# A change to a kernel

A Trainium2 kernel in raw Bass. Each change is traced through the code before it is run; then its result is given, and at the end why.

## The inputs

From the reference program:

~~~python
kernel_name = 'mk_seq_postln_d1_jaxref_r8_9094c1'
~~~

The reference program's inputs, by name, type and shape:

~~~text
L0_attn_x: float32 [2, 512, 512]
L0_attn_in_proj_w: float32 [18560, 512]
L0_attn_conv_w: float32 [10240, 1, 4]
L0_attn_conv_b: float32 [10240]
L0_attn_dt_bias: float32 [128]
L0_attn_A_log: float32 [128]
L0_attn_D: float32 [128]
L0_attn_norm_w: float32 [8192]
L0_attn_out_proj_w: float32 [512, 8192]
L0_ffn_lora_A: float32 [8, 16, 512]
L0_ffn_lora_B: float32 [8, 512, 16]
L0_ffn_W: float32 [512, 512]
L0_ffn_bias: float32 [512]
L0_ffn_lora_weights: float32 [8]
~~~

## The kernel

This version passes the check below. Parts that the changes do not touch are left out, as marked.

~~~python
import concourse.bass as bass
from concourse import mybir
from contextlib import ExitStack
F32 = mybir.dt.float32
F32R = mybir.dt.float32r
ALU = mybir.AluOpType
ACT = mybir.ActivationFunctionType
AX = mybir.AxisListType
P = 128
BATCH, SEQ, HID = 2, 512, 512
TOK = BATCH * SEQ
KC = HID // P
HEADS, HD, NST, GROUPS, TAPS = 128, 64, 128, 8, 4
INTER = HEADS * HD
CHUNKS = TOK // P
CPB = CHUNKS // BATCH
UNITS = 2 * GROUPS
UH = HEADS // UNITS
UT = UH * HD // P
GW = INTER // GROUPS
EPS = 1e-5
TILE_GATE, TILE_HS, TILE_B, TILE_C, TILE_DT = 0, INTER // P, 2 * INTER // P, 2 * INTER // P + GROUPS, 2 * INTER // P + 2 * GROUPS
WORK = [
    [[("G1", 0, (1,)), ("G1", 1, (1,))], [("G1", 2, (1,)), ("G1", 3, (1,))], [("H", 0, (0, 1))], [("H", 1, (0, 1))],
     [("H", 2, (0, 1))], [("H", 3, (0, 1))], [("G0", 0, (0,)), ("G0", 1, (0,))], [("G0", 2, (0,)), ("G0", 3, (0,))]],
    [[("G1", 0, (1,)), ("G1", 1, (1,))], [("G1", 2, (1,)), ("G1", 3, (1,)), ("B", 0, (0, 1))],
     [("C", 0, (0, 1))], [("H", 0, (0, 1))], [("H", 1, (0, 1))], [("H", 2, (0, 1)), ("G0", 0, (0,))],
     [("H", 3, (0, 1)), ("G0", 1, (0,))], [("G0", 2, (0,)), ("G0", 3, (0,))]],
]
FIRST = [("DT", 0, (0, 1)), ("B", 0, (0, 1)), ("G0", 0, (0,)), ("C", 0, (0, 1)), ("G0", 1, (0,)), ("H", 0, (0, 1)),
         ("H", 1, (0, 1)), ("H", 2, (0, 1)), ("H", 3, (0, 1)), ("G0", 2, (0,)), ("G0", 3, (0,))]
class Tile:
    def __init__(self, kind, j, batches, n, item, e):
        self.kind, self.j, self.batches, self.n, self.item, self.e = kind, j, batches, n, item, e
def _tiles(work, e):
    out, n, item = [], 0, 0
    for step_e, chunk, (kind, j, batches) in work:
        out.append((step_e, chunk, Tile(kind, j, batches, n, item, step_e)))
        n, item = n + 1, item + len(batches)
    return out, n, item
_pro, PRE_TILES, PRE_ITEMS = _tiles([(1, 7, w) for w in FIRST], 1)
PROLOGUE = [t for _, _, t in _pro]
_all, GRP_TILES, GRP_ITEMS = _tiles([(e, c, w) for e in range(2) for c in range(8) for w in WORK[e][c]], 0)
STEP_TILES = [[[t for te, tc, t in _all if (te, tc) == (e, c)] for c in range(8)] for e in range(2)]
LOOP_TILES = [t for _, _, t in _all]
BANKS = 3
assert PRE_ITEMS % BANKS == 0 and GRP_ITEMS % BANKS == 0 and GRP_TILES % 2 == 0
WO_LOADS = {STEP_TILES[0][4][0].n: (0, 1, (0, 1, 2, 3)), STEP_TILES[1][4][0].n: (1, 0, (0, 1)), 2: (0, 0, (2, 3))}
def wait(eng, sem, value):
    if not (isinstance(value, int) and value <= 0):
        eng.wait_ge(sem, value)
def bcast(ap, at, n):
    dims = [list(d) for d in ap.ap]
    return bass.AP(tensor=ap.tensor, offset=ap.offset, ap=dims[:at] + [[0, n]] + dims[at:])
def mixer_ffn_kernel(nc, x_t, x_tok, w_t, unit_chan, group_chan, dt_bias, a_log, wo_t,
                     ffn_w, lora_a, lora_b, lora_w, ffn_bias, eye, upper, out):
    ctx = ExitStack()
    with ctx:
        def sb(name, shape, dt=F32):
            return ctx.enter_context(nc.sbuf_tensor(name, shape, dt))
        def sem(name):
            return ctx.enter_context(nc.semaphore(name))
        def pair(name):
            return [sem(f"{name}{i}") for i in range(2)]
        acum_d = nc.dram_tensor("acum_d", (CHUNKS, HEADS, P), F32, kind="Internal").ap()
        eacum_d = nc.dram_tensor("eacum_d", (CHUNKS, 2, HEADS // 2, P), F32, kind="Internal").ap()
        elast_d = nc.dram_tensor("elast_d", (HEADS, CHUNKS), F32, kind="Internal").ap()
        tok_d = nc.dram_tensor("tok_d", (P, UNITS, 3 * CHUNKS * UH), F32, kind="Internal").ap()
# ... lines 69 to 87 left out
        ysq = sb("ysq", [P, UT, P])
        g_hi, g_lo = sb("g_hi", [P, UT, P], F32R), sb("g_lo", [P, UT, P], F32R)
        state = sb("state", [P, UH, HD])
        acc = sb("acc", [P, CHUNKS, HID])
        half = sb("half", [P, CHUNKS, HID])
        sqs = sb("sqs", [P, CHUNKS, P])
# ... lines 94 to 98 left out
        ones = sb("ones", [P, 1])
# ... lines 100 to 103 left out
        stats = sb("stats", [P, 2, 6])
        mv = sb("mv", [P, 2, 2])
        var_eps = sb("var_eps", [P, 2, CHUNKS])
        rstd = sb("rstd", [P, 2, CHUNKS])
# ... lines 108 to 113 left out
        proj = [ctx.enter_context(nc.psum_tensor(f"proj{i}", [P, SEQ], F32)) for i in range(BANKS)]
        p_hid = ctx.enter_context(nc.psum_tensor("p_hid", [P, UH, HD], F32))
        p_yd = ctx.enter_context(nc.psum_tensor("p_yd", [P, UT, P], F32))
        p_st = ctx.enter_context(nc.psum_tensor("p_st", [P, 512], F32))
        p_out = ctx.enter_context(nc.psum_tensor("p_out", [P, HID], F32))
        p_misc = ctx.enter_context(nc.psum_tensor("p_misc", [P, 512], F32))
# ... lines 120 to 136 left out
        gated, ghi_ready, glo_ready, sq_ready, sqs_ready = sem("gated"), sem("ghi_ready"), sem("glo_ready"), sem("sq_ready"), sem("sqs_ready")
# ... lines 138 to 140 left out
        var_ready, var_taken, rs_ready = sem("var_ready"), sem("var_taken"), sem("rs_ready")
# ... lines 142 to 145 left out
        bn_done, ln_stats, ln_rstd = pair("bn_done"), pair("ln_stats"), pair("ln_rstd")
# ... lines 147 to 150 left out
        ln_turned, yt_copied, ffn_out, ffn_sum = sem("ln_turned"), sem("yt_copied"), sem("ffn_out"), sem("ffn_sum")
# ... lines 152 to 154 left out
            "p (u q c h) -> p u q c h", u=UNITS, q=3, c=CHUNKS)
        ffn_ops = hs[:, 0, :, :].rearrange("p a b -> p (a b)")
        ffn_w_sb = ffn_ops[:, 0:KC * HID].rearrange("p (k n) -> p k n", k=KC)
        lora_a_sb = ffn_ops[:, KC * HID:(KC + 1) * HID]
        lora_b_sb = ffn_ops[:, (KC + 1) * HID:(KC + 2) * HID]
        bias_sb = ffn_ops[:, (KC + 2) * HID:(KC + 3) * HID]
        last_sqs = lambda t: bT[:, t * P:(t + 1) * P]
        yT = lambda t: raw[:, t % 2, :].rearrange("p (k l) -> p k l", k=KC)
        G = GROUPS - 1
        FFN_BANK = lambda t: proj[1 + t % 2][:]
        block = ctx.enter_context(nc.Block())
        def step(g, e, c):
            return g * 16 + (8 * e + c)
        def carried(g, e, c):
            return g * 12 + (6 * e + 3 * (c // CPB) + c % CPB)
        def updates(g, e, c):
            return g * 12 + (6 * e + 3 * (c // CPB) + min(c % CPB + 1, 3))
        def bslot(c):
            return c - c // CPB
        def decays(g, e, c):
            return g * 8 + (4 * e + 2 * (c // CPB) + min(c % CPB, 2))
        def after(e, c):
            return (0, e, c + 1) if c < 7 else ((0, 1, 0) if e == 0 else (1, 0, 0))
        def ahead(e, c, n):
            k = 8 * e + c + n
            return k // 16, k % 16 // 8, k % 8
        def dslot(c):
            return 0 if c % 2 else 1 + c // 2 % 2
        def decay_round(g, e, c):
            return 8 * g + (4 * e + c // 2 + 1) if c % 2 else 4 * g + (2 * e + c // 4 + 1)
        def tile_n(g, t):
            return t.n if g is None else g * GRP_TILES + (PRE_TILES + t.n)
        def item_n(g, t, i):
            return t.item + i if g is None else g * GRP_ITEMS + (PRE_ITEMS + t.item + i)
        def bank(t, i):
            return (t.item + i) % BANKS
        def bank_use(g, t, i):
            k = (t.item + i) // BANKS + 1
            return k if g is None else g * (GRP_ITEMS // BANKS) + (PRE_ITEMS // BANKS + k)
        def conv_n(g, t, i):
            if g is None:
                return sum(2 for s in PROLOGUE if s.kind in "BCH" and s.n < t.n) + i + 1
            before = sum(2 for s in LOOP_TILES if s.kind in "BCH" and s.n < t.n)
            return g * (2 * (2 * UT + 2)) + (2 * (UT + 2) + before + i + 1)
        def unit_of(g, t):
            if g is None:
                return 0
            return 2 * g + (t.e if t.kind == "G1" else t.e + 1)
        def uslot_of(t):
            return t.e if t.kind == "G1" else 1 - t.e
        def wslot(g, t):
            return (t.n if g is None else PRE_TILES + t.n) % 2
        def tiles_of(e, c, last):
            return [t for t in STEP_TILES[e][c] if not (last and e == 1 and t.kind != "G1")]
        def split_after(e, c, i, last):
            n = STEP_TILES[e][c][i].n + 2
            off, t = divmod(n, GRP_TILES)
            t = LOOP_TILES[t]
            if last and (off or (t.e == 1 and t.kind != "G1")):
                return None
            return off, t
        def groups(body):
            for g in range(GROUPS):
                body(g, g == GROUPS - 1)
        def raw_round(g, t):
            return t.n // 2 + 1 if g is None else g * (GRP_TILES // 2) + ((PRE_TILES + t.n) // 2 + 1)
        def wo_src(j):
            return wo_raw[:, j, :] if j < 2 else c_new[:, (j - 2) * HID:(j - 1) * HID]
        def chan_count(g, t):
            if g is None:
                return 16
            return 48 * g + (32 if t.e == 0 else 80)
        def free_w(eng, g, t):
            seq = PROLOGUE if g is None else LOOP_TILES
            k = t.n - 2
            if k >= 0:
                eng.wait_ge(proj_ready, item_n(g, seq[k], len(seq[k].batches) - 1) + 1)
            elif g is not None:
                if g == 0:
                    p = PROLOGUE[k]
                    eng.wait_ge(proj_ready, item_n(None, p, len(p.batches) - 1) + 1)
                else:
                    p = LOOP_TILES[k]
                    eng.wait_ge(proj_ready, item_n(g - 1, p, len(p.batches) - 1) + 1)
        def load_unit(q, u, slot):
            q.dma_start(tok[:, slot].rearrange("p a b c -> p (a b c)"),
                         tok_d[:, bass.ds(u, 1), :].rearrange("p o n -> p (o n)")).then_inc(unit_loaded[slot], 16)
            load_elast(q, u, slot)
        def load_elast(q, u, slot):
            src = elast_d[bass.ds(u * UH, UH), :].rearrange("a b -> (a b)")
            q.dma_start(elast[:, slot].rearrange("p a b -> p (a b)"),
                         bass.AP(tensor=src.tensor, offset=src.offset, ap=[[0, P], [1, UH * CHUNKS]])).then_inc(unit_loaded[slot], 16)
        def load_channels(q, u, slot):
            q.dma_start(uch[:, slot, :], unit_chan[bass.ds(u, 1)].rearrange("o p n -> p (o n)")).then_inc(unit_loaded[slot], 16)
        def load_group(q, g):
            q.dma_start(gch[:].rearrange("p a b -> p (a b)"),
                         group_chan[bass.ds(g, 1)].rearrange("o p n -> p (o n)")).then_inc(group_loaded, 16)
        def load_decay(q, g, e, c):
            wait(q, yd_ready, step(g, e, c) - (1 if c % 2 else 3))
            src = acum_d[c, (2 * g + e) * UH:(2 * g + e + 1) * UH, :]
            q.dma_start(decay[:, dslot(c)].rearrange("p a b -> p (a b)"),
                        bass.AP(tensor=src.tensor, offset=src.offset, ap=[[0, P], [1, UH * P]])).then_inc(decay_loaded[dslot(c)], 16)
        def load_eac(q, g, e, c):
            wait(q, dh_ready, 0 if step(g, e, c) == 1 else step(g, e, c))
            for h2 in range(2):
                src = eacum_d[c, h2, (2 * g + e) * UT:(2 * g + e + 1) * UT, :]
                q.dma_start(eac[h2 * HD:(h2 + 1) * HD].rearrange("p a b -> p (a b)"),
                             bass.AP(tensor=src.tensor, offset=src.offset,
                                     ap=[[0, HD], [1, UT * P]])).then_inc(eac_loaded, 16)
        @block.sync
        def _(sp):
            def load_w(g, t):
                n = tile_n(g, t) - 1
                if g is None and t.n < 2:
                    n = 0
                wait(sp, w_hi_ready, n)
                wait(sp, w_lo_ready, n)
                sp.dma_start(raw[:, wslot(g, t), :], w_src(g, t)).then_inc(raw_loaded[wslot(g, t)], 16)
            def load_wo(g, e, j):
                n = (2 * g + (e - 1)) * UT + (j + 1)
                wait(sp, wo_hi_ready, n)
                wait(sp, wo_lo_ready, n)
                sp.dma_start(wo_src(j), wo_t[bass.ds((2 * g + e) * UT + j, 1)].rearrange("o p n -> p (o n)")
                             ).then_inc(wo_loaded[j], 16)
            def w_src(g, t):
                if t.kind == "DT":
                    at = TILE_DT
                elif t.kind in "BC":
                    at = {"B": TILE_B, "C": TILE_C}[t.kind] + (0 if g is None else g + 1)
                else:
                    at = (TILE_HS if t.kind == "H" else TILE_GATE) + unit_of(g, t) * UT + t.j
                return w_t[bass.ds(at, 1)].rearrange("o p n -> p (o n)")
# ... lines 287 to 323 left out
            def load_tile(g, t, last):
                if last and t.e == 1 and t.kind != "G1":
                    return
                load_w(g, t)
                if t.n in WO_LOADS:
                    off, we, js = WO_LOADS[t.n]
                    if not (last and off) and (g + off, we) != (0, 0):
                        for j in js:
                            load_wo(g + off, we, j)
# ... lines 333 to 361 left out
            for t in range(CHUNKS):
                if t < CHUNKS - 1:
                    sp.wait_ge(normed, t + 1)
                else:
                    sp.wait_ge(last_normed, 1)
                sp.dma_start(out[t], acc[:, t, :]).then_inc(stored, 16)
            sp.wait_ge(stored, 16 * CHUNKS)
        @block.tensor
        def _(pe):
            def project(g, t):
                n = tile_n(g, t)
                ws = wslot(g, t)
                pe.wait_ge(w_hi_ready, n + 1)
                pe.wait_ge(w_lo_ready, n + 1)
                for i, b in enumerate(t.batches):
                    dst = proj[bank(t, i)]
                    wait(pe, proj_free[bank(t, i)], bank_use(g, t, i) - 1)
                    cols = slice(b * SEQ, (b + 1) * SEQ)
                    for k in range(KC):
                        if t.kind == "DT":
                            pe.wait_ge(x_lo_ready, KC * i + k + 1)
                        nc.tensor.matmul(dst[:], w_hi[:, ws, k, :], x_hi[:, k, cols], start=(k == 0), stop=False)
                        nc.tensor.matmul(dst[:], w_hi[:, ws, k, :], x_lo[:, k, cols], start=False, stop=False)
                        mm = nc.tensor.matmul(dst[:], w_lo[:, ws, k, :], x_hi[:, k, cols], start=False, stop=(k == KC - 1))
                    mm.then_inc(proj_ready, 1)
            def front(g, e, c):
                u = 2 * g + e
                wait(pe, xdt_ready, step(g, e, c))
                if c == 0 or c == CPB:
                    pe.wait_ge(hs_ready, 8 * u + (8 if c else 7 if u else 4))
                for j in range(UT):
                    mm = nc.tensor.transpose(p_hid[:, 2 * j:2 * j + 2, :].rearrange("p a b -> p (a b)"),
                                             hs[:, e, j, c * P:(c + 1) * P], ident[:])
                mm.then_inc(hid_ready, 1)
                if e == 0:
                    if c % CPB == 0:
# ... lines 398 to 403 left out
                    if c % CPB != CPB - 1:
                        mm = nc.tensor.transpose(p_misc[:, P:2 * P], bT[:, cols], ident[:])
                    mm.then_inc(cb_ready, 1)
            def project_out(g, e, c):
                s = step(g, e, c)
# ... lines 409 to 423 left out
                for j in range(UT):
                    nc.tensor.matmul(p_out[:], g_hi[:, j, :], wo_hi[:, j, :], start=(j == 0), stop=False)
                    nc.tensor.matmul(p_out[:], g_hi[:, j, :], wo_lo[:, j, :], start=False, stop=False)
                    mm = nc.tensor.matmul(p_out[:], g_lo[:, j, :], wo_hi[:, j, :], start=False, stop=(j == UT - 1))
                mm.then_inc(out_ready, 1)
            def carried_out(g, e, c):
                pe.wait_ge(state_ready, updates(g, e, c - 1))
                for j in range(UT):
                    mm = nc.tensor.matmul(p_st[:, j * P:(j + 1) * P],
                                          state[:, 2 * j:2 * j + 2, :].rearrange("p a b -> p (a b)"),
                                          cT[:, c * P:(c + 1) * P], start=True, stop=True)
                mm.then_inc(yoff_ready, 1)
            def norm_sum(g, c, last):
                pe.wait_ge(sqs_ready, step(g, 1, c) + 1)
                pe.wait_ge(cb_taken, 8 * g + (8 if c < 6 or last else c + 3))
                wait(pe, var_taken, 8 * g + c)
                if last:
                    nc.tensor.matmul(p_misc[:, 2 * P:2 * P + 1], sqs[:, c, :], ones[:], start=True, stop=False)
                mm = nc.tensor.matmul(p_misc[:, 2 * P:2 * P + 1], last_sqs(c) if last else sqs[:, c, :], ones[:], start=not last, stop=True)
                mm.then_inc(var_ready, 1)
            def to_tokens(n, src):
                banks = [p_hid[:].rearrange("p a b -> p (a b)"), p_yd[:].rearrange("p a b -> p (a b)")]
                for h in range(2):
                    if n == 2:
                        pe.wait_ge(dt_turned, h + 1)
                    else:
                        wait(pe, tok_laid, n + h - 3)
                    for i in range(4):
                        mm = nc.tensor.transpose(banks[h][:, i * P:(i + 1) * P], src[:, (4 * h + i) * P:(4 * h + i + 1) * P], ident[:])
                    mm.then_inc(pe_pre, 1)
            def fold_lora(k):
                if k == 0:
                    pe.wait_ge(ffn_loaded, 80)
                    pe.wait_ge(coef_ready, 1)
                    for tile in LOOP_TILES:
                        if tile.kind == "G1" and tile.e == 1:
                            pe.wait_ge(proj_free[bank(tile, 0)], bank_use(G, tile, 0))
                wait(pe, w_folded, k - 1)
                nc.tensor.matmul(FFN_BANK(k), lora_a_sb[:, k * P:(k + 1) * P], lora_b_sb, start=True, stop=False)
                nc.tensor.matmul(FFN_BANK(k)[:, k * P:(k + 1) * P], ident[:], ident[:], start=False, stop=True).then_inc(lora_ready, 1)
            def turn(t):
                pe.wait_ge(centred, t + 1)
                wait(pe, yt_copied, t)
                for k in range(KC):
                    mm = nc.tensor.transpose(proj[0][:, k * P:(k + 1) * P], acc[:, t, k * P:(k + 1) * P], ident[:])
                mm.then_inc(ln_turned, 1)
            def ffn(t):
                pe.wait_ge(w_folded, KC)
                wait(pe, ffn_sum, t - 1)
                pe.wait_ge(yt_copied, t + 1)
                for k in range(KC):
                    mm = nc.tensor.matmul(FFN_BANK(t), yT(t)[:, k, :], ffn_w_sb[:, k, :], start=(k == 0), stop=(k == KC - 1))
                mm.then_inc(ffn_out, 1)
            def running_sums():
                for h, psum in enumerate((p_st, p_out)):
                    pe.wait_ge(dt_turned, h + 1)
                    for i in range(4):
                        c = 4 * h + i
                        mm = nc.tensor.matmul(psum[:, i * P:(i + 1) * P], sc[1][:, c * P:(c + 1) * P], tri[:], start=True, stop=True)
                    mm.then_inc(summed, 1)
            for t in PROLOGUE[:5]:
                project(None, t)
            pe.wait_ge(cst_loaded, 64)
# ... lines 487 to 502 left out
            def body(g, last):
                for e in range(2):
                    for c in range(8):
                        s = step(g, e, c)
                        todo = list(tiles_of(e, c, last))
                        ffn_step = last and e == 1
                        if c % CPB and not (ffn_step and c > 1):
                            carried_out(g, e, c)
                        if todo:
                            project(g, todo.pop(0))
                        if e == 1 and c > 1:
                            norm_sum(g, c - 2, last)
                        elif e == 0 and c < 2 and not (g == 0):
                            norm_sum(g - 1, 6 + c, False)
                        pe.wait_ge(xdt_ready, s + 1)
                        pe.wait_ge(mix_ready, s + 1)
                        wait(pe, y_ready, s)
                        for h in range(UH):
                            mm = nc.tensor.matmul(p_yd[(h % 2) * HD:(h % 2 + 1) * HD, h // 2, :],
                                                  xdt[:, h, :], decay[:, dslot(c), h, :], start=True, stop=True)
                        mm.then_inc(yd_ready, 1)
                        off, ne, ncn = after(e, c)
                        if not (last and off):
                            front(g + off, ne, ncn)
                        if c % CPB != CPB - 1:
# ... lines 528 to 531 left out
                            nc.tensor.matmul(p_st[:], b_hi[:, bslot(c), :], xl, start=False, stop=False)
                            nc.tensor.matmul(p_st[:], b_lo[:, bslot(c), :], xh, start=False, stop=True).then_inc(st_ready, 1)
                        if ffn_step and c >= 4:
                            ffn(c - 4)
# ... lines 536 to 560 left out
                            fold_lora(2)
                            fold_lora(3)
            groups(body)
            turn(5)
            ffn(4)
            project_out(G, 1, 7)
            norm_sum(G, 7, True)
            turn(6)
            ffn(5)
            ffn(6)
            turn(7)
            ffn(7)
        @block.scalar
        def _(act):
            def split_hi(g, t):
                s = wslot(g, t)
                act.wait_ge(raw_loaded[s], 16 * raw_round(g, t))
                free_w(act, g, t)
                nc.scalar.activation(w_hi[:, s].rearrange("p a b -> p (a b)"), raw[:, s, :], ACT.Copy).then_inc(w_hi_ready, 1)
            def drain_proj(g, t, items=(0, 1)):
                for i, b in enumerate(t.batches):
# ... lines 582 to 595 left out
                    else:
                        k = "BC".index(t.kind)
                        if t.kind == "C":
                            wait(act, c_ready, 0 if g is None else 2 * g + 2)
                            wait(act, wo_lo_ready, 0 if g is None else (2 * g + 2) * UT)
                        dst, w, bias = (bT, c_new)[k][:, cols], gch[:, k, 3:4], gch[:, k, 4:5]
                        act.wait_ge(group_loaded, 16 if g is None else 16 * g + 32)
                    nc.scalar.activation(dst, src, ACT.Identity, scale=w, bias=bias).then_inc(tap3_done, 1)
            def silus(g, tiles, items=(0, 1)):
                for t in tiles:
                    for i, b in enumerate(t.batches):
# ... lines 607 to 613 left out
                        elif t.kind == "B":
                            nc.scalar.activation(bT[:, cols], bT[:, cols], ACT.Silu).then_inc(b_ready, 1)
                        else:
                            nc.scalar.activation(cT[:, cols], c_new[:, cols], ACT.Silu).then_inc(c_ready, 1)
            def lookahead(g, e, c, i, last):
                nxt = split_after(e, c, i, last)
                if nxt:
                    split_hi(g + nxt[0], nxt[1])
            def wo_split_hi(g, e, js):
                for j in js:
                    act.wait_ge(wo_loaded[j], 32 * g + 16 * (e + 1))
                    wait(act, out_ready, step(g, e, 0))
                    nc.scalar.activation(wo_hi[:, j, :], wo_src(j), ACT.Identity,
                                         scale=norm_w(e, j)).then_inc(wo_hi_ready, 1)
            def centre(t):
                act.wait_ge(mean_ready, t + 1)
                nc.scalar.activation(acc[:, t, :], acc[:, t, :], ACT.Identity, bias=minus_mean[:, 0, t:t + 1]).then_inc(centred, 1)
            def normalize(t):
                act.wait_ge(shift_ready, t + 1)
                nc.scalar.activation(acc[:, t, :], acc[:, t, :], ACT.Identity, scale=rstd[:, 1, t:t + 1],
                                     bias=shift[:, t:t + 1]).then_inc(normed, 1)
            def copy_turned(t):
                act.wait_ge(ln_turned, t + 1)
                wait(act, ffn_out, t - 1)
                nc.scalar.activation(yT(t), proj[0][:].rearrange("p (k l) -> p k l", k=KC),
                                     ACT.Copy).then_inc(yt_copied, 1)
            def gaps(g, e, c):
                act.wait_ge(decay_loaded[dslot(c)], 16 * decay_round(g, e, c))
                if c == 0 and not (2 * g + e == 0):
                    act.wait_ge(unit_loaded[e], 48 * g + 32)
                for h in range(UH):
                    ins = nc.scalar.activation(decay[:, dslot(c), h, :], decay[:, dslot(c), h, :], ACT.Relu, scale=-1.0,
                                               bias=tok[:, e, 0, c, h:h + 1])
                ins.then_inc(gap_ready, 1)
            def high_gated(s):
                wait(act, out_ready, s)
                nc.scalar.activation(g_hi[:].rearrange("p a b -> p (a b)"), y[:].rearrange("p a b -> p (a b)"),
                                     ACT.Copy).then_inc(ghi_ready, 1)
            def save_half(g, c):
                act.wait_ge(out_ready, step(g, 0, c) + 1)
                wait(act, out_added, 8 * g - 7 + c)
                nc.scalar.activation(half[:, c, :], p_out[:], ACT.Copy).then_inc(half_saved, 1)
            def exps(c):
                nc.scalar.activation(decay[:, dslot(c)], decay[:, dslot(c)], ACT.Exp, scale=-1.0).then_inc(exp_ready, 1)
            def lay_tokens(n, q):
                banks = [p_hid[:].rearrange("p a b -> p (a b)"), p_yd[:].rearrange("p a b -> p (a b)")]
                for h in range(2):
                    act.wait_ge(pe_pre, 2 * n + h + 1)
                    nc.scalar.activation(tok_all[:, :, q, 4 * h:4 * h + 4, :].rearrange("p u c h -> p c u h"),
                                         banks[h].rearrange("p (c u h) -> p c u h", c=4, u=UNITS),
                                         ACT.Copy).then_inc(tok_laid, 1)
# ... lines 665 to 684 left out
            act.wait_ge(pool_pre, 1)
            nc.scalar.activation(sc[3], sc[2], ACT.Identity, bias=ones[:]).then_inc(act_pre, 1)
            drain_proj(None, PROLOGUE[1], (1,))
            act.wait_ge(act_pre, 3)
# ... lines 689 to 730 left out
            def body(g, last):
                for e in range(2):
                    for c in range(8):
# ... lines 734 to 748 left out
                                gaps(g + o3, e3, c3)
                        else:
                            gaps(g, e, c + 1)
                            act.wait_ge(gap_ready, s + (2 if last and o2 else 3))
                            exps(c + 1)
                            if not (last and o2):
                                exps(c2)
                        late = c == 1 or (last and e == 1)
                        act.wait_ge(gated, s + 1)
                        wait(act, sqs_ready, s)
                        nc.scalar.activation(ysq[:], y[:], ACT.Square).then_inc(sq_ready, 1)
                        if not late:
                            high_gated(s)
                        if e == 0 and c > 1:
                            save_half(g, c - 1)
                        elif e == 1 and c == 0:
                            save_half(g, 7)
                        if c == 0 and (g, e) != (0, 0):
                            wo_split_hi(g, e, (0, 1))
# ... lines 768 to 795 left out
        def _(pool):
            def split_lo(g, t):
                s = wslot(g, t)
                pool.wait_ge(w_hi_ready, tile_n(g, t) + 1)
                nc.gpsimd.tensor_tensor(w_lo[:, s].rearrange("p a b -> p (a b)"), raw[:, s, :],
                                        w_hi[:, s].rearrange("p a b -> p (a b)").bitcast(F32), ALU.subtract).then_inc(w_lo_ready, 1)
            def split_both(g, t):
                s = wslot(g, t)
                pool.wait_ge(raw_loaded[s], 16 * raw_round(g, t))
                free_w(pool, g, t)
                nc.gpsimd.tensor_copy(w_hi[:, s].rearrange("p a b -> p (a b)"), raw[:, s, :]).then_inc(w_hi_ready, 1)
                split_lo(g, t)
            def decay_hidden(g, e, c):
                if c % CPB == CPB - 1:
                    return
                pool.wait_ge(xdt_ready, step(g, e, c) + 1)
                wait(pool, st_ready, updates(g, e, c) - 1)
                n = updates(g, e, c)
                nc.gpsimd.tensor_tensor(xd[:], xdt[:], bcast(tok[:, e, 2, c, :], 2, HD), ALU.mult).then_inc(xd_scaled, 1)
                pool.wait_ge(xd_scaled, n)
                nc.gpsimd.tensor_copy(xd_hi[:], xd[:]).then_inc(xdhi_ready, 1)
                pool.wait_ge(xdhi_ready, n)
                nc.gpsimd.tensor_tensor(xd_lo[:], xd[:], xd_hi[:].bitcast(F32), ALU.subtract).then_inc(xd_ready, 1)
            def skip(g, e, c):
                if c == 0 or c == CPB:
                    u = 2 * g + e
                    pool.wait_ge(hs_ready, 8 * u + (8 if c else 7 if u else 4))
                nc.gpsimd.tensor_tensor(dh[:], hs[:, e, :, c * P:(c + 1) * P], bcast(d_skip(e), 2, P), ALU.mult
                                        ).then_inc(dskip_done if c % CPB else dh_ready, 1)
# ... lines 825 to 892 left out
            def inv_rms(g, c):
                pool.wait_ge(var_taken, 8 * g + c + 1)
                nc.gpsimd.tensor_tensor(rs[:, c:c + 1], var[:, c:c + 1], minus_half[:], ALU.pow).then_inc(rs_ready, 1)
            def lagged_rms(g, e, c):
                if e == 1 and c > 1:
                    inv_rms(g, c - 2)
                elif e == 0 and c < 2 and not (g == 0):
                    inv_rms(g - 1, 6 + c)
            def rstd_of(w, t):
                pool.wait_ge(ln_stats[w], t + 1)
                nc.gpsimd.tensor_tensor(rstd[:, w, t:t + 1], var_eps[:, w, t:t + 1], minus_half[:], ALU.pow).then_inc(ln_rstd[w], 1)
            def shift_of(t):
                pool.wait_ge(ln_rstd[1], t + 1)
                nc.gpsimd.tensor_tensor(shift[:, t:t + 1], minus_mean[:, 1, t:t + 1], rstd[:, 1, t:t + 1], ALU.mult).then_inc(shift_ready, 1)
# ... lines 907 to 921 left out
        def _(dve):
# ... lines 923 to 935 left out
            def conv(g, t):
                for i in range(len(t.batches)):
                    for shift in (1, 2, 3):
                        tap(g, t, i, shift)
# ... lines 940 to 954 left out
            def mix(g, e, c):
                dve.wait_ge(exp_ready, step(g, e, c) + 1)
                dve.wait_ge(cb_taken, 8 * g + (c + 1 if e == 0 else 8))
                nc.vector.tensor_tensor(decay[:, dslot(c)], decay[:, dslot(c)], bcast(cb[:, c, :], 1, UH), ALU.mult).then_inc(mix_ready, 1)
            def add_out(g, c):
                dve.wait_ge(out_ready, step(g, 1, c) + 1)
                dve.wait_ge(half_saved, 8 * g + c + 1)
                nc.vector.tensor_tensor(half[:, c, :], half[:, c, :], p_out[:], ALU.add).then_inc(out_summed, 1)
            def take_var(g, c):
                dve.wait_ge(var_ready, 8 * g + c + 1)
                wait(dve, rs_ready, 8 * g + c)
                nc.vector.tensor_scalar(var[:, c:c + 1], p_misc[:, 2 * P:2 * P + 1], 1.0 / GW, EPS, ALU.mult, ALU.add).then_inc(var_taken, 1)
            def wo_split_lo(g, e, js):
                for j in js:
                    dve.wait_ge(wo_hi_ready, (2 * g + e) * UT + (j + 1))
                    nc.vector.scalar_tensor_tensor(out=wo_lo[:, j, :], in0=wo_src(j), scalar=norm_w(e, j),
                                                   in1=wo_hi[:, j, :].bitcast(F32), op0=ALU.mult, op1=ALU.subtract).then_inc(wo_lo_ready, 1)
            def low_gated(s):
                dve.wait_ge(ghi_ready, s + 1)
                nc.vector.tensor_tensor(g_lo[:].rearrange("p a b -> p (a b)"), y[:].rearrange("p a b -> p (a b)"),
                                        g_hi[:].rearrange("p a b -> p (a b)").bitcast(F32), ALU.subtract).then_inc(glo_ready, 1)
            def scale_off(g, e, c):
                dve.wait_ge(yoff_ready, carried(g, e, c))
                dve.wait_ge(eac_loaded, 32 * carried(g, e, c))
                nc.vector.tensor_tensor(eac[:], p_st[:].rearrange("p (a b) -> p a b", a=UT), eac[:],
                                        ALU.mult).then_inc(yoff_scaled, 1)
            def add_normed(g, c):
                dve.wait_ge(rs_ready, 8 * g + c + 1)
                dve.wait_ge(out_summed, 8 * g + c + 1)
                wait(dve, out_added, 8 * g + c)
                nc.vector.scalar_tensor_tensor(out=acc[:, c, :], in0=half[:, c, :], scalar=rs[:, c:c + 1], in1=acc[:, c, :],
                                               op0=ALU.mult, op1=ALU.add).then_inc(out_added, 1)
            def ln_stats_1(w, t):
                if w == 0:
                    dve.wait_ge(out_added, 8 * G + t + 1)
                else:
                    dve.wait_ge(ffn_sum, t + 1)
                nc.vector.bn_stats(stats[:, w, :], acc[:, t, :]).then_inc(bn_done[w], 1)
            def ln_stats_2(w, t):
                dve.wait_ge(bn_done[w], 2 * t + 1)
                nc.vector.bn_aggr(mv[:, w, :], stats[:, w, :]).then_inc(bn_done[w], 1)
            def ln_stats_3(w, t):
                dve.wait_ge(bn_done[w], 2 * t + 2)
                mean = nc.vector.tensor_scalar(minus_mean[:, w, t:t + 1], mv[:, w, 0:1], -1.0, None, ALU.mult)
                if w == 0:
                    mean.then_inc(mean_ready, 1)
                nc.vector.tensor_scalar(var_eps[:, w, t:t + 1], mv[:, w, 1:2], EPS, None, ALU.add).then_inc(ln_stats[w], 1)
            def ln_begin(w, t):
                ln_stats_1(w, t)
                ln_stats_2(w, t)
                ln_stats_3(w, t)
            def add_ffn(t):
                dve.wait_ge(ffn_out, t + 1)
                dve.wait_ge(ln_rstd[0], t + 1)
                nc.vector.scalar_tensor_tensor(out=acc[:, t, :], in0=FFN_BANK(t), scalar=rstd[:, 0, t:t + 1], in1=bias_sb,
                                               op0=ALU.mult, op1=ALU.add).then_inc(ffn_sum, 1)
            def fold_weight(k):
                dve.wait_ge(lora_ready, k + 1)
                nc.vector.tensor_tensor(ffn_w_sb[:, k, :], ffn_w_sb[:, k, :], FFN_BANK(k), ALU.add).then_inc(w_folded, 1)
            count = [0]
            def chain(ins):
                count[0] += 1
                ins.then_inc(dve_pre, 1)
                dve.wait_ge(dve_pre, count[0])
            pre_taps = iter([(t, i, shift) for t in PROLOGUE if t.kind in "BCH" for i in range(BATCH) for shift in (1, 2, 3)])
            def taps(n):
                for _ in range(n):
                    tap(None, *next(pre_taps))
            for b in range(BATCH):
                for k in range(KC):
                    cols = slice(b * SEQ, (b + 1) * SEQ)
                    dve.wait_ge(x_hi_ready, KC * b + k + 1)
                    nc.vector.tensor_tensor(x_lo[:, k, cols], x_raw[:, k, cols], x_hi[:, k, cols].bitcast(F32),
                                            ALU.subtract).then_inc(x_lo_ready, 1)
# ... lines 1029 to 1040 left out
            for h, psum in enumerate((p_st, p_out)):
                dve.wait_ge(summed, h + 1)
                nc.vector.tensor_scalar(sc[2][:, h * SEQ:(h + 1) * SEQ], psum[:], small[:, 2:3], -1.0, ALU.mult,
                                        ALU.mult).then_inc(scanned, 1)
            taps(21)
            front(0, 0, 0)
            mix(0, 0, 0)
            wo_split_lo(0, 0, (0, 1))
            def body(g, last):
                for e in range(2):
                    for c in range(8):
# ... lines 1052 to 1067 left out
                            take_var(g - 1, 6 + c)
                        if c == 1 and (g, e) != (0, 0):
                            wo_split_lo(g, e, (1, 2, 3))
                        dve.wait_ge(yd_ready, s + 1)
                        dve.wait_ge(dh_ready, s + 1)
                        wait(dve, ghi_ready, s)
                        wait(dve, sq_ready, s)
                        wait(dve, glo_ready, s)
                        nc.vector.tensor_tensor(y[:], p_yd[:], dh[:], ALU.add).then_inc(y_ready, 1)
                        if e == 1 and 1 < c < 7:
                            take_var(g, c - 2)
                        if c % CPB != CPB - 1:
                            dve.wait_ge(st_ready, updates(g, e, c))
                            pst = p_st[:].rearrange("p (a b) -> p a b", a=UH)
                            if c % CPB:
                                dve.wait_ge(state_decayed, decays(g, e, c))
                                nc.vector.tensor_tensor(state[:], state[:], pst, ALU.add).then_inc(state_ready, 1)
                            else:
                                nc.vector.tensor_copy(state[:], pst).then_inc(state_ready, 1)
# ... lines 1087 to 1104 left out
                                add_normed(g - 1, 7)
                        lns = [(w, c - (2, 5)[w]) for w in range(2) if ffn_step and c >= (2, 5)[w]]
                        if ffn_step and c in (1, 2, 4, 5, 6):
                            scale_off(g, e, c + 1)
                        if ffn_step and c == 7:
                            ln_begin(0, 5)
                            lns = lns[1:]
                        for ln in lns:
                            ln_stats_1(*ln)
                        dve.wait_ge(sq_ready, s + 1)
                        sq_view = ysq[:].rearrange("p a b -> p b a")
                        if e == 0:
                            wait(dve, var_ready, 8 * g - 7 + c)
                            nc.vector.tensor_reduce(sqs[:, c, :], sq_view, AX.X, ALU.add).then_inc(sqs_ready, 1)
                        elif last:
                            for ln in lns:
                                ln_stats_2(*ln)
                            nc.vector.tensor_reduce(last_sqs(c), sq_view, AX.X, ALU.add).then_inc(sqs_ready, 1)
                        else:
                            wait(dve, sqs_ready, s)
                            nc.vector.tensor_tensor(ysq[:, 0, :], ysq[:, 0, :], sqs[:, c, :], ALU.add).then_inc(sqt_ready, 1)
                            dve.wait_ge(sqt_ready, 8 * g + c + 1)
                            nc.vector.tensor_reduce(sqs[:, c, :], sq_view, AX.X, ALU.add).then_inc(sqs_ready, 1)
                        for ln in lns:
                            ln_stats_3(*ln)
                        if c != 1 and not ffn_step:
                            low_gated(s)
# ... lines 1132 to 1159 left out
                        if ffn_step and c == 1:
                            dve.wait_ge(ffn_loaded, 80)
                            nc.vector.tensor_scalar(lora_b_sb, lora_b_sb, lw[:], 2.0, ALU.mult, ALU.mult).then_inc(coef_ready, 1)
            groups(body)
            add_normed(G, 6)
            ln_begin(0, 6)
            ln_begin(1, 3)
            add_ffn(4)
            add_out(G, 7)
            take_var(G, 7)
            ln_begin(1, 4)
            add_normed(G, 7)
            ln_begin(0, 7)
            for t in range(5, CHUNKS):
                add_ffn(t)
                ln_begin(1, t)
            dve.wait_ge(ln_rstd[1], CHUNKS)
            nc.vector.tensor_scalar(acc[:, CHUNKS - 1, :], acc[:, CHUNKS - 1, :], mv[:, 1, 0:1], rstd[:, 1, CHUNKS - 1:CHUNKS],
                                    ALU.subtract, ALU.mult).then_inc(last_normed, 1)
def kernel(L0_attn_x, L0_attn_in_proj_w, L0_attn_conv_w, L0_attn_conv_b, L0_attn_dt_bias, L0_attn_A_log, L0_attn_D,
           L0_attn_norm_w, L0_attn_out_proj_w, L0_ffn_lora_A, L0_ffn_lora_B, L0_ffn_W, L0_ffn_bias, L0_ffn_lora_weights):
    import numpy as np
    import concourse.bacc as bacc
    from concourse.bass_utils import run_bass_kernel_spmd
    def lay(a):
        return np.ascontiguousarray(np.asarray(a))
# ... lines 1186 to 1211 left out
    ins = [nc.dram_tensor(k, a.shape, mybir.dt.from_np(a.dtype), kind="ExternalInput").ap() for k, a in arrays.items()]
    out = nc.dram_tensor("out", (CHUNKS, P, HID), F32, kind="ExternalOutput").ap()
# ... lines 1214 to 1217 left out
~~~

## The check

Each version is built for the chip and then run in the instruction-level simulator with its race detector on. The run must end, and the outputs must be finite and agree with the reference within bounds. A version can fail by a data race, a semaphore race, a deadlock, NaN or inf, wrong values, a read of memory that it has not written, or a refusal by the build. The simulator fills memory that was never written with NaN and refuses most reads of bytes that still belong to an earlier tile.

## Change 1, to the kernel above

~~~diff
--- before.py
+++ after.py
@@ -19,6 +19,7 @@
 UT = UH * HD // P
 GW = INTER // GROUPS
 EPS = 1e-5
+HALVES = (slice(0, HID // 2), slice(HID // 2, HID))
 TILE_GATE, TILE_HS, TILE_B, TILE_C, TILE_DT = 0, INTER // P, 2 * INTER // P, 2 * INTER // P + GROUPS, 2 * INTER // P + 2 * GROUPS
 WORK = [
     [[("G1", 0, (1,)), ("G1", 1, (1,))], [("G1", 2, (1,)), ("G1", 3, (1,))], [("H", 0, (0, 1))], [("H", 1, (0, 1))],
@@ -161,6 +162,7 @@
         last_sqs = lambda t: bT[:, t * P:(t + 1) * P]
         yT = lambda t: raw[:, t % 2, :].rearrange("p (k l) -> p k l", k=KC)
         G = GROUPS - 1
+        PE_SQUARES = (0, 1, 2, 3)
         FFN_BANK = lambda t: proj[1 + t % 2][:]
         block = ctx.enter_context(nc.Block())
         def step(g, e, c):
@@ -173,6 +175,10 @@
             return c - c // CPB
         def decays(g, e, c):
             return g * 8 + (4 * e + 2 * (c // CPB) + min(c % CPB, 2))
+        def squares(g, e, c):
+            if g == G and e == 1 and c > PE_SQUARES[-1]:
+                return step(g, e, c) + 1 - len(PE_SQUARES)
+            return step(g, e, c) + 1
         def after(e, c):
             return (0, e, c + 1) if c < 7 else ((0, 1, 0) if e == 0 else (1, 0, 0))
         def ahead(e, c, n):
@@ -434,12 +440,20 @@
                                           cT[:, c * P:(c + 1) * P], start=True, stop=True)
                 mm.then_inc(yoff_ready, 1)
             def norm_sum(g, c, last):
-                pe.wait_ge(sqs_ready, step(g, 1, c) + 1)
+                if last and c in PE_SQUARES:
+                    pe.wait_ge(sqs_ready, squares(g, 0, c))
+                    pe.wait_ge(sq_ready, step(g, 1, c) + 1)
+                else:
+                    pe.wait_ge(sqs_ready, squares(g, 1, c))
                 pe.wait_ge(cb_taken, 8 * g + (8 if c < 6 or last else c + 3))
                 wait(pe, var_taken, 8 * g + c)
                 if last:
                     nc.tensor.matmul(p_misc[:, 2 * P:2 * P + 1], sqs[:, c, :], ones[:], start=True, stop=False)
-                mm = nc.tensor.matmul(p_misc[:, 2 * P:2 * P + 1], last_sqs(c) if last else sqs[:, c, :], ones[:], start=not last, stop=True)
+                if last and c in PE_SQUARES:
+                    for j in range(UT):
+                        mm = nc.tensor.matmul(p_misc[:, 2 * P:2 * P + 1], ysq[:, j, :], ones[:], start=False, stop=(j == UT - 1))
+                else:
+                    mm = nc.tensor.matmul(p_misc[:, 2 * P:2 * P + 1], last_sqs(c) if last else sqs[:, c, :], ones[:], start=not last, stop=True)
                 mm.then_inc(var_ready, 1)
             def to_tokens(n, src):
                 banks = [p_hid[:].rearrange("p a b -> p (a b)"), p_yd[:].rearrange("p a b -> p (a b)")]
@@ -467,13 +481,23 @@
                 for k in range(KC):
                     mm = nc.tensor.transpose(proj[0][:, k * P:(k + 1) * P], acc[:, t, k * P:(k + 1) * P], ident[:])
                 mm.then_inc(ln_turned, 1)
-            def ffn(t):
+            def ffn(t, between=None):
                 pe.wait_ge(w_folded, KC)
                 wait(pe, ffn_sum, t - 1)
                 pe.wait_ge(yt_copied, t + 1)
                 for k in range(KC):
+                    if k == 2 and between is not None:
+                        turn(between)
                     mm = nc.tensor.matmul(FFN_BANK(t), yT(t)[:, k, :], ffn_w_sb[:, k, :], start=(k == 0), stop=(k == KC - 1))
                 mm.then_inc(ffn_out, 1)
+            def last_ffn():
+                t = CHUNKS - 1
+                wait(pe, ffn_sum, t - 1)
+                pe.wait_ge(yt_copied, t + 1)
+                for cols in HALVES:
+                    for k in range(KC):
+                        mm = nc.tensor.matmul(FFN_BANK(t)[:, cols], yT(t)[:, k, :], ffn_w_sb[:, k, cols], start=(k == 0), stop=(k == KC - 1))
+                    mm.then_inc(ffn_out, 1)
             def running_sums():
                 for h, psum in enumerate((p_st, p_out)):
                     pe.wait_ge(dt_turned, h + 1)
@@ -510,7 +534,9 @@
                             carried_out(g, e, c)
                         if todo:
                             project(g, todo.pop(0))
-                        if e == 1 and c > 1:
+                        if ffn_step and 1 <= c <= 4:
+                            norm_sum(g, c - 1, last)
+                        elif e == 1 and c > 1 and not (last and c == 5):
                             norm_sum(g, c - 2, last)
                         elif e == 0 and c < 2 and not (g == 0):
                             norm_sum(g - 1, 6 + c, False)
@@ -567,9 +593,8 @@
             norm_sum(G, 7, True)
             turn(6)
             ffn(5)
-            ffn(6)
-            turn(7)
-            ffn(7)
+            ffn(6, between=7)
+            last_ffn()
         @block.scalar
         def _(act):
             def split_hi(g, t):
@@ -755,7 +780,10 @@
                                 exps(c2)
                         late = c == 1 or (last and e == 1)
                         act.wait_ge(gated, s + 1)
-                        wait(act, sqs_ready, s)
+                        if last and e == 1 and 1 <= c <= 4:
+                            act.wait_ge(var_ready, 8 * g + c)
+                        elif s > 0:
+                            act.wait_ge(sqs_ready, squares(g, e, c - 1) if c else s)
                         nc.scalar.activation(ysq[:], y[:], ACT.Square).then_inc(sq_ready, 1)
                         if not late:
                             high_gated(s)
@@ -1074,7 +1102,12 @@
                         wait(dve, sq_ready, s)
                         wait(dve, glo_ready, s)
                         nc.vector.tensor_tensor(y[:], p_yd[:], dh[:], ALU.add).then_inc(y_ready, 1)
-                        if e == 1 and 1 < c < 7:
+                        if last and e == 1:
+                            if 1 <= c <= 4:
+                                take_var(g, c - 1)
+                            elif c == 6:
+                                take_var(g, 4)
+                        elif e == 1 and 1 < c < 7:
                             take_var(g, c - 2)
                         if c % CPB != CPB - 1:
                             dve.wait_ge(st_ready, updates(g, e, c))
@@ -1111,7 +1144,8 @@
                             lns = lns[1:]
                         for ln in lns:
                             ln_stats_1(*ln)
-                        dve.wait_ge(sq_ready, s + 1)
+                        if not (ffn_step and c in PE_SQUARES):
+                            dve.wait_ge(sq_ready, s + 1)
                         sq_view = ysq[:].rearrange("p a b -> p b a")
                         if e == 0:
                             wait(dve, var_ready, 8 * g - 7 + c)
@@ -1119,7 +1153,8 @@
                         elif last:
                             for ln in lns:
                                 ln_stats_2(*ln)
-                            nc.vector.tensor_reduce(last_sqs(c), sq_view, AX.X, ALU.add).then_inc(sqs_ready, 1)
+                            if c not in PE_SQUARES:
+                                nc.vector.tensor_reduce(last_sqs(c), sq_view, AX.X, ALU.add).then_inc(sqs_ready, 1)
                         else:
                             wait(dve, sqs_ready, s)
                             nc.vector.tensor_tensor(ysq[:, 0, :], ysq[:, 0, :], sqs[:, c, :], ALU.add).then_inc(sqt_ready, 1)
@@ -1170,9 +1205,21 @@
             ln_begin(1, 4)
             add_normed(G, 7)
             ln_begin(0, 7)
-            for t in range(5, CHUNKS):
+            for t in range(5, CHUNKS - 1):
                 add_ffn(t)
                 ln_begin(1, t)
+            t = CHUNKS - 1
+            dve.wait_ge(ln_rstd[0], t + 1)
+            for h, cols in enumerate(HALVES):
+                dve.wait_ge(ffn_out, t + 1 + h)
+                nc.vector.scalar_tensor_tensor(out=acc[:, t, cols], in0=FFN_BANK(t)[:, cols], scalar=rstd[:, 0, t:t + 1],
+                                               in1=bias_sb[:, cols], op0=ALU.mult, op1=ALU.add).then_inc(ffn_sum, 1)
+                dve.wait_ge(ffn_sum, t + 1 + h)
+                nc.vector.bn_stats(stats[:, h, :], acc[:, t, cols]).then_inc(bn_done[h], 1)
+            dve.wait_ge(bn_done[0], 2 * CHUNKS + 1)
+            dve.wait_ge(bn_done[1], 2 * t + 1)
+            nc.vector.bn_aggr(mv[:, 1, :], stats[:].rearrange("p a b -> p (a b)")).then_inc(bn_done[1], 1)
+            ln_stats_3(1, t)
             dve.wait_ge(ln_rstd[1], CHUNKS)
             nc.vector.tensor_scalar(acc[:, CHUNKS - 1, :], acc[:, CHUNKS - 1, :], mv[:, 1, 0:1], rstd[:, 1, CHUNKS - 1:CHUNKS],
                                     ALU.subtract, ALU.mult).then_inc(last_normed, 1)
~~~

### Trace

1. Hunks in order.
 - `HALVES`: two 256-column slices. `PE_SQUARES = (0, 1, 2, 3)`.
 - `squares()`: a new count for `sqs_ready`.
 - `norm_sum`: last group c 0..3 reads `ysq` on PE into `p_misc[:, 256:257]`, and its waits change.
 - `ffn(t, between)`: `turn(7)` into `proj[0]` sits inside the group in `FFN_BANK(6)`.
 - `last_ffn`: two column groups in `FFN_BANK(7)`, two `ffn_out` increments.
 - PE body: `norm_sum` one step earlier for last e=1, c 1..4.
 - ACT: `Square` waits on `var_ready` or on `squares()`.
 - DVE: `take_var` moved; the `sq_ready` wait and the reduce are dropped for c 0..3.
 - DVE tail: t=7 in halves over `acc`, `stats`, `bn_done`, `ffn_sum`.

2. `sqs_ready` counts. G=7, so step(7,1,0)=120. After e=0, c=7 the count is 120. Steps 120..123 add nothing, and c=4 makes it 121. `squares(7,1,4)` = 124+1-4 = 121, and `squares(7,1,7)` = 127+1-4 = 124. For c=2 on PE, `squares(7,0,2)` = 115, met in e=0. Other groups give step+1 as before. On ACT, c=0 uses `s` = 120, and c=5 uses 121. The counts are consistent.

3. `ysq` ownership in the last half. PE reads it after `pe.wait_ge(sq_ready, step(g, 1, c) + 1)`. ACT overwrites it at c=1..4 after `act.wait_ge(var_ready, 8 * g + c)`; at c=1 that is 57, the increment of `norm_sum(7,0)`. At c=4 it is 60, from `norm_sum(7,3)`, the last PE reader of `ysq`. At c=5 DVE's reduce of c=4 supplies 121. The dropped DVE wait covered only DVE's own reduce of `ysq`, also dropped. Next step's rewrite of `y` still has `wait(dve, sq_ready, s)`.

4. `norm_sum` arithmetic and order. The group is `sqs[:, c, :]` with start=True, then four `ysq[:, j, :]` with the last stop. Each is fp32 [128,128] against `ones` [128,1], the same sum the reduce and one matmul formed. PE calls it with 0,1,2,3 at c=1..4, nothing at c=5, 4 at c=6, 5 at c=7; the printed tail has 7, and 6 is in left-out lines. `take_var` does 0..3 at c=1..4 and 4 at c=6. PE at c=7 needs `var_taken` 61, given at DVE c=6. No index is skipped in the printed part.

5. Can the earlier `norm_sum` make a cycle? At step c PE waits for the square of c-1, which needs `gated` of c-1, which follows the yd matmuls of step c-1, already issued. ACT's square at c waits on `norm_sum(c-1)`, which PE issues before yd(c), and `gated` for c already requires yd(c). That adds no backward edge. DVE's `take_var(g, 1)` at c=2 waits `rs_ready` 57, from Pool's `inv_rms(g, 0)` in Pool's step 2. The place of `lagged_rms` in Pool's body is left out. If it stood behind something DVE does later in step 2 there would be a cycle, but nothing printed shows that.

6. `ffn(6, between=7)`. `turn(7)` writes `proj[0]`, the open group is in `proj[1]`, so the start of one cannot clear the other's bits. `turn(7)` needs `centred` 8, hence DVE's `ln_begin(0, 7)`. DVE reaches that before `add_ffn(5)`, needing at most `ffn_out` 5 from ffn(4) and the step-127 work, all issued earlier on PE. `yt_copied` 7 was already required by `ffn(6)`. `copy_turned(7)` needs `ffn_out` 6, given by ffn(5), and writes `raw[:, 1]` while ffn(6) reads `raw[:, 0]`. ACT's tail order is left out.

7. The split statistics. `bn_done[0]` is 16 after `ln_begin(0, 7)`, and h=0 makes 17 = `2 * CHUNKS + 1`. `bn_done[1]` is 14 after t=6, h=1 makes 15 = `2 * t + 1`, the aggregate makes 16 = `2 * t + 2` for `ln_stats_3(1, 7)`. `stats[:, 0]` was last read by `bn_aggr(0, 7)`, already waited as 16; `stats[:, 1]` by the t=6 aggregate, waited as 14. `ffn_sum` goes 7, 8, 9, and the waits are 8 and 9. Two equal 256-element records of six values give [P,12], as the aggregate expects. Both `acc` halves precede `last_normed` through the aggregate, `ln_stats`, and `ln_rstd[1]`.

8. `last_ffn` accumulation. `FFN_BANK(7)` = `proj[2]`, declared `[P, SEQ]` F32: 512 × 4 = 2048 bytes, exactly one bank. Its previous user is ffn(5), and `wait(pe, ffn_sum, 6)` covers add_ffn(5). Half 0 runs four matmuls to columns 0:256, then half 1 starts in columns 256:512. The second start clears the bits of the whole bank, but half 0 is complete and its data stays. The values hold.

9. Does anything keep PE out of `proj[2]` while DVE reads half 0? The lines are `for cols in HALVES:` with `mm.then_inc(ffn_out, 1)` after each half, and no PE wait between them. DVE does `dve.wait_ge(ffn_out, t + 1 + h)`: 8 for h=0, then reads `FFN_BANK(t)[:, cols]` at once. At count 8 PE has only finished half 0; its next instructions write columns 256:512 of that bank over all 128 partitions. Count 9 guards only the second read. So the first `scalar_tensor_tensor` and half 1's four matmuls are unordered, on one bank and the same quadrants.

10. Do disjoint columns save it? The Trainium skill's PSUM page says a TensorE write and a VectorE access to one bank and quadrant at once raise the collision error even at disjoint columns, and PSUM must be guarded by bank. The printed kernel keeps that discipline: `norm_sum` waits on `cb_taken` although it writes column 256 of `p_misc`, apart from the score columns, and `ffn` previously incremented once for the whole bank.

11. Is the overlap likely in time? PE goes from half 0 directly to half 1, four fp32 matmuls of 256 columns. DVE has only `add_ffn(6)` and its t=6 statistics between it and the wait on 8, while half 0 also takes time. DVE may arrive at or after count 8, but no line makes it arrive after count 9.

12. Ranking. The count changes and the PE squares close. The Pool ordering in step 5 is unseen and carries no verdict. The printed fault is the same-bank PE write against DVE read in `last_ffn`, unordered on every schedule. The forecast is a PSUM bank conflict at the last token tile.

Verdict before the run: it fails with a data race (chance of passing: 27 in 100).

### Result

The version failed with a data race.

~~~text
PsumBankConflict: PSUM bank conflict (core 0): DVE READ(proj2) and the earlier PE WRITE(proj2) both use PSUM bank 2, partitions 0-31, and nothing orders them: the earlier instruction is PE instruction #7528 and engine DVE is only synchronized with PE instructions through #7524.
Prior Instruction I-11385 :  PE Matmult out=[dt.float32@proj2_set+256:[[512, 128], [1, 256]]] in=[dt.float32@hs_set+1792:[[8192, 128], [1, 256]], dt.float32@raw_set+896:[[1024, 128], [1, 128]]] start_tensor_calc=False stop_tensor_calc=True tile_size=(128, 128) tile_position=(0, 0)  update:S[ffn_out]++1
Current Instruction I-23152 : DVE TensorScalarPtr wait:S[ffn_out]>=8 out=[dt.float32@acc_set+3584:[[4096, 128], [1, 256]]] in=[dt.float32@proj2_set:[[512, 128], [1, 256]], dt.float32@rstd_set+7:[[16, 128], [1, 1]], dt.float32@hs_set+3072:[[8192, 128], [1, 256]]] op0=AluOpType.mult reverse0=False op1=AluOpType.add reverse1=False apply_transpose=False is_tensor_scalar_addr=False is_scalar_tensor_tensor=True is_tensor_tensor_scan=False negate_second_output=False  update:S[ffn_sum]++1
~~~

## Trying a fix

Step 9 names it: DVE's `ffn_out` >= 8 reaches PE #7524, while PE #7528 writes `proj2` from column 256 in the same bank 2. Half 1 needs another bank; `proj[0]` is free once `pe.wait_ge(yt_copied, t + 1)` passes, so the overlap stays.

~~~diff
--- before.py
+++ after.py
@@ -495,7 +495,7 @@
                 wait(pe, ffn_sum, t - 1)
                 pe.wait_ge(yt_copied, t + 1)
-                for cols in HALVES:
+                for dst, cols in zip((FFN_BANK(t), proj[0][:]), HALVES):
                     for k in range(KC):
-                        mm = nc.tensor.matmul(FFN_BANK(t)[:, cols], yT(t)[:, k, :], ffn_w_sb[:, k, cols], start=(k == 0), stop=(k == KC - 1))
+                        mm = nc.tensor.matmul(dst[:, cols], yT(t)[:, k, :], ffn_w_sb[:, k, cols], start=(k == 0), stop=(k == KC - 1))
                     mm.then_inc(ffn_out, 1)
             def running_sums():
@@ -1213,5 +1213,6 @@
             for h, cols in enumerate(HALVES):
                 dve.wait_ge(ffn_out, t + 1 + h)
-                nc.vector.scalar_tensor_tensor(out=acc[:, t, cols], in0=FFN_BANK(t)[:, cols], scalar=rstd[:, 0, t:t + 1],
+                src = (FFN_BANK(t), proj[0][:])[h]
+                nc.vector.scalar_tensor_tensor(out=acc[:, t, cols], in0=src[:, cols], scalar=rstd[:, 0, t:t + 1],
                                                in1=bias_sb[:, cols], op0=ALU.mult, op1=ALU.add).then_inc(ffn_sum, 1)
                 dve.wait_ge(ffn_sum, t + 1 + h)
~~~

Half 0 stays in `proj[2]` and half 1 goes to `proj[0]`, so DVE's first read shares no bank with PE's later writes. `yt_copied` 8 covers ACT's read of `turn(7)`, and `ffn_out` 9 covers half 1's sum. All counts and the PSUM total stay. The remaining risk is a fault in the split statistics or the left-out tail that the first stop hid; steps 6 and 7 leave little of it. Chance of passing: 90 in 100.

The patched version passed the check.

The pass confirms that the bank shared between PE and DVE was the fault and shows no second one; the patched version was not run on a chip. The patch cures it: both halves, both `ffn_out` increments and the overlap stay, and no wait is added. `proj[1]` would also serve for the second half, but PE would first have to wait for `ffn_sum` 7, the increment of `add_ffn(6)`.

## Why change 1 failed

The rule comes from the Trainium skill's PSUM page: two engines on one bank and quadrant must be ordered, and disjoint columns do not excuse them. Before the change, `ffn(7)` incremented `ffn_out` once, after its last matmul, so the count of 8 covered every write to the bank. A chip would be harmed too if the accesses overlapped: that page reports `PSUM_COLLISION` and wrong data for colliding readers.

The trace in hindsight. The forecast was right. Steps 9 and 10 decided it, and the run confirms them.

Step 11's "only `add_ffn(6)` and its t=6 statistics between it and the wait on 8" omits `dve.wait_ge(ln_rstd[0], t + 1)`, which also stands before that wait. This changes nothing in the finding.

Step 4 rested on left-out lines for `norm_sum` 6, step 5 for Pool's order and step 6 for ACT's tail. The patched version leaves them as they were, so its pass settles the step 5 cycle doubt in the simulator.

To carry over. When a matmul result in one PSUM bank is split into column groups that are signalled separately, check that the reader of the first group is ordered against the writes of the later groups, because the guard must be per bank and quadrant, not per column range.
